# A change to a kernel

A Trainium2 kernel in raw Bass. Each change is traced through the code before it is run; then its result is given, and at the end why.

## The inputs

From the reference program:

~~~python
kernel_name = 'mk_decoder_postln_d1_seqx_r2_d1cd95'
~~~

The reference program's inputs, by name, type and shape:

~~~text
x: float32 [4, 1024, 512]
ctx_1024: float32 [4, 1024, 512]
L0_attn_wq: float32 [512, 1024]
L0_attn_wk: float32 [512, 1024]
L0_attn_wv: float32 [512, 1024]
L0_attn_wo: float32 [1024, 512]
L0_attn_rel_emb: float32 [32, 16]
L0_xattn_Wq: float32 [512, 512]
L0_xattn_bq: float32 [512]
L0_xattn_Wk: float32 [512, 512]
L0_xattn_bk: float32 [512]
L0_xattn_Wv: float32 [512, 512]
L0_xattn_bv: float32 [512]
L0_xattn_Er: float32 [1024, 32]
L0_ffn_Wg: float32 [512, 16]
L0_ffn_bg: float32 [16]
L0_ffn_w1: float32 [16, 512, 512]
L0_ffn_b1: float32 [16, 1]
L0_ffn_w2: float32 [16, 512, 512]
L0_ffn_b2: float32 [16, 1]
L0_ffn_w3: float32 [16, 512, 512]
L0_ffn_b3: float32 [16, 1]
~~~

## The kernel

This version passes the check below. Parts that the changes do not touch are left out, as marked.

~~~python
from contextlib import ExitStack
import numpy as np
import concourse.bass as bass
from concourse import mybir
F32 = mybir.dt.float32
F32R = mybir.dt.float32r
U32 = mybir.dt.uint32
ALU = mybir.AluOpType
ACT = mybir.ActivationFunctionType
AX = mybir.AxisListType
P = 128
S, D = 1024, 512
DC = D // P
ST = S // P
HALF = 512
HEADS = 16
DKV = 64
PAIRS = HEADS // 2
INNER = HEADS * DKV
IC = INNER // P
BUCKETS = 32
LINE = 2 * S
TOEP = 2 * S - P
DH = 32
QUADS = HEADS * DH // P
# ... lines 26 to 30 left out
XV = QUADS * ST
# ... lines 32 to 35 left out
UNITS = [(qd, t, hs) for qd in range(QUADS) for t in range(ST)
         for hs in ([(0, 1, 2, 3)] if t < ST // 2 else [(0, 1), (2, 3)])]
NU = len(UNITS)
FIRST = [sum(len(u[2]) for u in UNITS[:i]) for i in range(NU + 1)]
TURNS = [-(-len(hs) * (t + 1) // 4) for _, t, hs in UNITS]
TURN0 = [sum(TURNS[:i]) for i in range(NU + 1)]
LAST = [max(i for i, u in enumerate(UNITS) if u[:2] == (v // ST, v % ST)) for v in range(XV)]
XSCALE = float(DH) ** -0.5
E, TOPK = 16, 128
EPS = 1e-5
BIG = 3.0e38
EXTRA = 2
# ... lines 48 to 54 stand in the diff
            return nc.dram_tensor(name, shape, F32, kind="Internal").ap()
        lines_d = dram("lines_d", [HEADS, LINE])
        rows_d = dram("rows_d", [HEADS, P, LINE])
        skew_d = dram("skew_d", [XV, HPQ * P * S])
        x2_d = dram("x2_d", [B * S, D])
        y_d = dram("y_d", [B * S, D])
        logit_d = dram("logit_d", [B, E, S])
        def sem(name):
            return ctx.enter_context(nc.semaphore(name))
        psum = ctx.enter_context(nc.psum_tensor("psum", [P, 8, HALF], F32))
        SLOT = [psum[:, 0:2, :].rearrange("p a n -> p (a n)"), psum[:, 2:4, :].rearrange("p a n -> p (a n)")]
        PT = [psum[:, 4, :], psum[:, 5, :]]
        OB = [psum[:, 6, :], psum[:, 7, :]]
        TURN = [psum[:, 4, :], psum[:, 5, :], psum[:, 6, :]]
        OSUM = psum[:, 7, 0:2 * P]
        const_loaded = sem("const_loaded")
# ... lines 71 to 76 stand in the diff
        ct_loaded = sem("ct_loaded")
        w_loaded = sem("w_loaded")
        wx_loaded = [sem(f"wx_loaded{i}") for i in range(QUADS)]
        table_loaded = [sem("table_a_loaded"), sem("table_b_loaded")]
        xt_free = sem("xt_free")
        w_free = sem("w_free")
        wo_free = sem("wo_free")
        ct_free = sem("ct_free")
        table_free = [sem("table_a_free"), sem("table_b_free")]
        q_projected = sem("q_projected")
        k_projected = sem("k_projected")
# ... lines 88 to 106 left out
        q_ready = sem("q_ready")
        k_ready = sem("k_ready")
# ... lines 109 to 116 left out
        max_ready = sem("max_ready")
# ... lines 118 to 127 left out
        x_added = sem("x_added")
        masked = sem("masked")
        x2_ready = sem("x2_ready")
        x2_stored = sem("x2_stored")
        logits_out = sem("logits_out")
        dve_self = sem("dve_self")
        def sbp(name, shape, dt=F32):
            return ctx.enter_context(nc.sbuf_tensor(name, shape, dt))
        ident = sbp("ident", [P, P])
        wg_sb = sbp("wg_sb", [P, DC, E])
# ... lines 138 to 141 left out
        base_sb = sbp("base_sb", [B * E, 1])
        stats = sbp("stats", [P, ST, 6])
# ... lines 144 to 149 left out
        def sb(name, shape, dt=F32):
            return attn.enter_context(nc.sbuf_tensor(name, shape, dt))
        xt = sb("xt", [P, DC, S])
        xr = sb("xr", [P, ST, D])
        wct = sb("wct", [P, DC * S])
        wo_sb = wct[:, :].rearrange("p (c n) -> p c n", c=IC)
        w_all = sb("w_all", [P, WXN])
        w_sb = w_all[:, 0:3 * DC * P].rearrange("p (a c n) -> p a c n", a=3, c=DC)
        table = [sb("table_a", [P, TOEP]), sb("table_b", [P, TOEP])]
# ... lines 159 to 161 left out
        qf, kf, vt = xq[:, 0, :], xk[:, 0, :], xv[:, 0, :, :]
# ... lines 163 to 176 left out
        skw = [big[:, 2 * i:2 * i + 2, :].rearrange("p a n -> p (a n)") for i in range(4)]
        scx = [sc_all[:, 2 * i:2 * i + 2, :].rearrange("p a n -> p (a n)") for i in range(2)]
# ... lines 179 to 186 stand in the diff
        HEAD = (slice(0, DKV), slice(DKV, P))
        rel_sb = sc[0][0:BUCKETS, 0:HEADS]
        onehot_sb = big[0:BUCKETS, 0:2, :].rearrange("p a n -> p (a n)").rearrange("p (c n) -> p c n", c=4)
        line_sb = big[0:HEADS, 2:4, :].rearrange("p a n -> p (a n)").rearrange("p (c n) -> p c n", c=4)
# ... lines 191 to 200 left out
        def probs_t(j):
            h, t = j % 2, j // 2
# ... lines 203 to 250 stand in the diff
                    sp.dma_start(wx_sb[qd], wx[qd]).then_inc(wx_loaded[qd], 16)
                load_wx(0, w_free)
                load_wx(1, table_free[0])
                load_wx(2, table_free[1])
# ... lines 255 to 258 left out
                def load_skewed(u):
                    qd, t, heads = UNITS[u]
                    v, w, nh = qd * ST + t, width(t), len(heads)
                    if u >= 4:
                        sp.wait_ge(max_ready, FIRST[u - 3])
                    sp.wait_ge(rel_stored[v % 3], 16 * (v // 3 + 1))
                    at = skew_d[v, P * w * heads[0] + P - 1:P * w * heads[0] + P]
                    src = bass.AP(tensor=at.tensor, offset=at.offset, ap=[[w - 1, P], [P * w, nh], [1, w]])
# ... lines 267 to 276 left out
                        load_skewed(0)
                        load_skewed(1)
# ... lines 279 to 299 stand in the diff
                        pool.wait_ge(sums_inverted, k + 1)
                        pool.tensor_scalar(sc[k % 4][:, :], sc[k % 4][:, :], pinv[:, k % 4:k % 4 + 1], 1.0,
                                           ALU.mult, ALU.mult).then_inc(probs_scaled, 1)
# ... lines 303 to 310 left out
                def add_output(v):
                    pool.wait_ge(ot_scaled, v + 1)
                    cols = xr[:, v % ST, P * (v // ST):P * (v // ST) + P]
                    pool.tensor_tensor(cols, o_part[:, v % 4, :], cols, ALU.add).then_inc(x_added, 1)
# ... lines 315 to 320 left out
                for i in range(4):
                    pool.sem_inc(skew_loaded[i], -16 * (NU // 4))
        @block.scalar
        def _(act):
            def exp_tile(k, tile, least, total, release=None):
                act.wait_ge(max_ready, k + 1)
# ... lines 327 to 329 left out
                               ).then_inc(probs_ready, 1)
            def root_of_variance():
# ... lines 332 to 354 stand in the diff
                    act.copy(probs_t(j)[:, 0:4, :], TURN[2 * j % 3].rearrange("p (c n) -> p c n", c=4)).then_inc(pt_by_act, 1)
                def store_o(hp, g):
                    act.wait_ge(o_ready, g + 1)
                    act.copy(big[:, bass.ds(hp, 1), QG * g:QG * g + QG].rearrange("p a n -> p (a n)"),
                             OSUM).then_inc(o_free, 1)
                def exponentials(t):
                    for h in range(2):
# ... lines 362 to 364 left out
                        if t == ST - 1:
                            act.sem_inc(table_free[h], 1)
                def soften(hp, more):
# ... lines 368 to 370 left out
                    act.copy(vt[:, 0:4, :], PT[0].rearrange("p (t d) -> p t d", t=4)).then_inc(v_by_act, 1)
# ... lines 372 to 381 left out
                    if more:
                        copy_q()
                    copy_turned(ST - 1, 0)
                    copy_turned(ST - 1, 1)
                    store_o(hp, GROUPS - 1)
# ... lines 387 to 393 stand in the diff
                def copy_block(r):
                    a, qd = BLOCKS[r]
                    act.wait_ge(block_for_act, sum(ON_ACT[:r + 1]))
                    act.activation((xq, xk)[a][:, qd, :], SLOT[r % 2], ACT.Identity,
                                   bias=wx_sb[qd][:, WXN - 2 + a:WXN - 1 + a]).then_inc(block_by_act, 1)
                def copy_rel(qd, j):
                    t, n = CHUNKS[j]
                    v, m = qd * ST + t, min(HALF, width(t) - n)
                    act.wait_ge(rel_for_act, NCH * qd + j + 1)
                    if v >= 3:
                        act.wait_ge(rel_stored[v % 3], 16 * (v // 3))
# ... lines 405 to 411 stand in the diff
                        copy_rel(qd, j)
# ... lines 413 to 417 left out
                def copy_xturned(u, g):
# ... lines 419 to 423 left out
                    act.copy(ptx[v % 2][:, at:at + n], TURN[m % 3][:, 0:n]).then_inc(pt_by_act, 1)
# ... lines 425 to 445 left out
                act.sem_inc(max_ready, -FIRST[NU])
# ... lines 447 to 453 stand in the diff
                ins.then_inc(dve_self, 1)
                dve.wait_ge(dve_self, 1)
                dve.sem_inc(dve_self, -1)
            def normalize_rows():
                for t in range(ST):
                    ins = dve.bn_aggr(mv[:, t, :], stats[:, t, :])
                done(ins)
                dve.tensor_scalar(veps[:, :], mv[:, :, 1], EPS, None, ALU.add).then_inc(var_ready, 1)
# ... lines 462 to 464 left out
                done(dve.tensor_tensor(inv[:, :], inv[:, :], veps[:, :], ALU.mult))
                done(dve.tensor_tensor(root[:, :], root[:, :], inv[:, :], ALU.add))
                done(dve.tensor_scalar(root[:, :], root[:, :], 0.5, None, ALU.mult))
                done(dve.reciprocal(rstd[:, :], root[:, :]))
# ... lines 469 to 486 stand in the diff
                        dve.wait_ge(table_loaded[h], 16)
                        dve.sem_inc(table_loaded[h], -16)
                    dve.wait_ge(scores_ready, k + 1)
                    off = P * (ST - 1 - t)
                    dve.tensor_tensor_reduce(sc[k % 4][:, :], SLOT[h], table[h][:, off:off + S], -1.0,
                                             BIG, ALU.add, ALU.min, nmax[:, k % 4:k % 4 + 1]
                                             ).then_inc(max_ready, 1)
# ... lines 494 to 503 left out
                def add_biases(more):
# ... lines 505 to 513 left out
                    dve.tensor_copy(vt[:, 4:8, :], PT[1].rearrange("p (t d) -> p t d", t=4)).then_inc(v_by_dve, 1)
# ... lines 515 to 525 left out
                    if more:
                        copy_k()
                    copy_turned(ST - 1, 1)
# ... lines 529 to 535 stand in the diff
                dve.wait_ge(xr_loaded, 16)
                dve.sem_inc(xr_loaded, -16)
                for t in range(ST):
                    dve.wait_ge(y_ready, t + 1)
                    done(dve.tensor_tensor(xr[:, t, :], SLOT[t % 2][:, 0:D], xr[:, t, :], ALU.add))
                    dve.sem_inc(y_added, 1)
                    ins = dve.bn_stats(stats[:, t, :], xr[:, t, :])
# ... lines 543 to 549 stand in the diff
                    if a == 1:
                        dve.tensor_scalar(xk[:, qd, :], SLOT[r % 2], wx_sb[qd][:, WXN - 1:WXN], None, ALU.add
                                          ).then_inc(block_by_dve, 1)
                    else:
                        bias = bv_sb[:, P * qd:P * qd + P].rearrange("p (a n) -> p a n", a=1).to_broadcast([P, ST, P])
                        dve.tensor_tensor(xv[:, qd, :, :], SLOT[r % 2].rearrange("p (t n) -> p t n", t=ST), bias,
                                          ALU.add).then_inc(block_by_dve, 1)
                def copy_rel(qd, j):
# ... lines 558 to 562 left out
                    dve.tensor_copy(relb[v % 3][:, 2:4, n:n + m], psum[:, 6:8, 0:m]).then_inc(rel_by_dve, 1)
# ... lines 564 to 586 left out
                def invert_xsums(v):
                    dve.wait_ge(probs_ready, FIRST[LAST[v] + 1])
                    dve.reciprocal(xinv[:, HPQ * v:HPQ * v + HPQ], xsum[:, HPQ * v:HPQ * v + HPQ]
                                   ).then_inc(xsums_inverted, 1)
                def scale_output(v):
                    dve.wait_ge(ot_turned, v + 1)
                    dve.wait_ge(xsums_inverted, v + 1)
                    if v >= 4:
                        dve.wait_ge(x_added, v - 3)
                    scale = xinv[:, HPQ * v:HPQ * v + HPQ].rearrange("p (h a) -> p h a", a=1).to_broadcast([P, HPQ, DH])
                    dve.tensor_tensor(o_part[:, v % 4, :].rearrange("p (h d) -> p h d", h=HPQ),
# ... lines 598 to 604 stand in the diff
                            for i in range(nh * part, nh * part + nh):
                                add_relative(u, i)
                        if 1 <= u < NU + 1:
# ... lines 608 to 611 left out
                        if part == 0:
                            for v in range(XV):
                                if LAST[v] + 1 == u:
# ... lines 615 to 634 stand in the diff
                    ins = dve.tensor_scalar(lg[:, HALF * n:HALF * n + HALF], OB[n][0:E, :], bg_sb[:, 0:1], None,
                                            ALU.add)
                done(ins)
# ... lines 638 to 640 left out
        def _(pe):
            def transpose_rows(between=None):
                for t in range(ST):
# ... lines 644 to 646 left out
                    for c in range(DC):
                        mm = pe.transpose(PT[t % 2][:, P * c:P * c + P], xr[:, t, P * c:P * c + P], ident[:, :])
                    mm.then_inc(pt_for_dve if t % 2 else pt_for_act, 1)
# ... lines 650 to 652 left out
                pe.wait_ge(pt_by_dve, ST // 2)
# ... lines 654 to 676 stand in the diff
                        for c in range(DC):
                            mm = pe.matmul(PT[n][:, P * t:P * t + P], xt[:, c, tok:tok + P],
                                           w_sb[:, 2, c, :], start=(c == 0), stop=(c == DC - 1))
                    mm.then_inc((v_for_act, v_for_dve)[n], 1)
                def score(t):
                    if t == 0:
                        pe.wait_ge(q_ready, 1)
                        pe.sem_inc(q_ready, -1)
                        pe.wait_ge(k_ready, 1)
                        pe.sem_inc(k_ready, -1)
                    else:
                        pe.wait_ge(slot_read, 2 * t)
                    for n in range(2):
                        for h in range(2):
                            mm = pe.matmul(psum[:, 2 * h + n, :], qf[HEAD[h], P * t:P * t + P],
# ... lines 692 to 721 left out
                def attend(more):
# ... lines 723 to 745 left out
                    pe.sem_inc(probs_scaled, -TP)
# ... lines 747 to 754 stand in the diff
                pe.wait_ge(o_free, 2)
# ... lines 756 to 758 left out
                for t in range(ST):
                    if t >= 2:
                        pe.wait_ge(y_added, t - 1)
                    for c in range(IC):
                        mm = pe.matmul(SLOT[t % 2][:, 0:D], big[:, c, P * t:P * t + P], wo_sb[:, c, :],
                                       start=(c == 0), stop=(c == IC - 1))
                    mm.then_inc(y_ready, 1)
# ... lines 766 to 787 left out
                def project_xv(r, t):
                    for c in range(DC):
                        mm = pe.matmul(SLOT[r % 2][:, P * t:P * t + P], ct[:, c, P * t:P * t + P],
                                       wxw[BLOCKS[r][1]][:, 2, c, :], start=(c == 0), stop=(c == DC - 1))
                    return mm
                def first_xv(t):
                    mm = project_xv(1, t)
                    if t == ST - 1:
                        mm.then_inc(block_for_dve, 1)
                def relative(qd, j):
# ... lines 798 to 804 left out
                    for h in range(HPQ):
                        mm = pe.matmul(psum[:, 4 + h, 0:m], xq[DH * h:DH * h + DH, qd, P * t:P * t + P],
                                       er_sb[DH * h:DH * h + DH, S - w + n:S - w + n + m], start=True, stop=True)
# ... lines 808 to 813 stand in the diff
                for part in range(4):
# ... lines 815 to 829 left out
                pe.wait_ge(block_by_dve, len(BLOCKS) - sum(ON_ACT))
# ... lines 831 to 836 stand in the diff
                    if u >= 1:
                        pe.wait_ge(max_ready, FIRST[u])
                    for n in range(0, w, HALF):
                        m = min(HALF, w - n)
                        for i, h in enumerate(heads):
                            at = span(u, i).start + n
                            mm = pe.matmul(SCORES[:, at:at + m], xq[DH * h:DH * h + DH, qd, P * t:P * t + P],
                                           xk[DH * h:DH * h + DH, qd, n:n + m], start=True, stop=True)
                            if n + m == w:
                                mm.then_inc(scores_ready, 1)
# ... lines 847 to 870 left out
                def turn_back(v):
                    pe.wait_ge(ot_copied, v + 1)
                    pe.transpose(OTURNED, ot_sb[:, v % 2, :], ident[:, :]).then_inc(ot_turned, 1)
                for u in range(NU + 4):
                    if u < NU:
                        xscore(u)
                    for part in range(2):
# ... lines 878 to 881 left out
                        for v in range(XV):
                            if part == 0 and LAST[v] + 3 == u:
                                turn_back(v)
                            if part == 1 and LAST[v] + 2 == u:
                                xweigh(v)
# ... lines 887 to 895 stand in the diff
                pe.sem_inc(rel_by_dve, -NCH * QUADS)
# ... lines 897 to 908 stand in the diff
            return ffn.enter_context(nc.sbuf_tensor(name, shape, dt))
        pr = sf("pr", [ROWS, S])
        left = [sf("left0", [ROWS, S]), sf("left1", [ROWS, S])]
# ... lines 912 to 917 left out
        vals = sf("vals", [P, B, E])
        rows = sf("rows", [P, B, E + 1], U32)
        idx_g = sf("idx_g", [P, B], U32)
        idx_s = sf("idx_s", [P, B], U32)
        w_e = [sf(f"w{n + 1}_sb", [P, DC, D]) for n in range(3)]
        tok = sf("tok", [P, B, D])
        tokT = sf("tokT", [P, DC, B * P])
        hid = [sf("hid1", [P, DC, B * P]), sf("hid2", [P, DC, B * P])]
# ... lines 926 to 932 left out
        BANK = [psum[:, i, :] for i in range(8)]
# ... lines 934 to 941 left out
        scattered = [sem(f"scattered{i}") for i in range(B)]
# ... lines 943 to 950 stand in the diff
        fin_loaded = [sem("fin0_loaded"), sem("fin1_loaded")]
# ... lines 952 to 956 left out
        def store_rows(sp, b):
            sp.wait_ge(fin_ready, b + 1)
            sp.dma_start(out[b].rearrange("(t p) d -> p t d", p=P), fin[b % 2][:, :, :]
                         ).then_inc(fin_stored[b % 2], 16)
        @block2.sync
        def _(sp):
            sp.dma_start(pr[:, :], logit_d.rearrange("b e n -> (b e) n")).then_inc(lg_loaded, 16)
            for n in range(2):
                sp.sem_inc(we_free[n], 1)
# ... lines 966 to 983 left out
        def _(pool):
# ... lines 985 to 996 left out
            with pool.Fori(0, E) as e:
# ... lines 998 to 1005 left out
                for b in range(B):
                    pool.indirect_dma_start(y_d, bass.IndirectOffsetOnAxis(ap=idx_s[:, b:b + 1], axis=0),
                                            oute[:, b, :], None, compute_op=ALU.add).then_inc(scattered[b], 16)
# ... lines 1009 to 1011 left out
            for b in range(B):
                pool.wait_ge(gathered[b], 16 * (E + 1))
            pool.sem_inc(experts_done, 1)
        @block2.scalar
        def _(act):
# ... lines 1017 to 1022 stand in the diff
        @block2.vector
        def _(dve):
            def done(ins):
                ins.then_inc(dve_self, 1)
                dve.wait_ge(dve_self, 1)
                dve.sem_inc(dve_self, -1)
            dve.wait_ge(lg_loaded, 16)
            done(dve.tensor_reduce(rmax[:, :], pr[:, :], AX.X, ALU.max))
            dve.tensor_scalar(rmax[:, :], rmax[:, :], -1.0, None, ALU.mult).then_inc(row_max_ready, 1)
# ... lines 1032 to 1042 left out
            dve.memset(rows[:, :, E:E + 1], 0)
            dve.tensor_scalar(row_no[:, :], top_at[:, :], base_sb[:, 0:1], None, ALU.add).then_inc(picked, 1)
            dve.wait_ge(picks_turned, 1)
# ... lines 1046 to 1070 stand in the diff
                f, i = fin[b % 2], b % 2
                dve.wait_ge(fin_loaded[i], 16 * (b // 2 + 1))
                for t in range(ST):
                    ins = dve.bn_stats(fstats[:, i, t, :], f[:, t, :])
                done(ins)
                for t in range(ST):
                    ins = dve.bn_aggr(fmv[:, i, t, :], fstats[:, i, t, :])
                done(ins)
                dve.tensor_scalar(fve[:, i, :], fmv[:, i, :, 1], EPS, None, ALU.add).then_inc(fin_var, 1)
# ... lines 1080 to 1086 left out
                for t in range(ST):
                    ins = dve.tensor_scalar(f[:, t, :], f[:, t, :], fmv[:, i, t, 0:1], finv[:, i, t:t + 1],
# ... lines 1089 to 1092 left out
        def _(pe):
            pe.wait_ge(picked, 1)
# ... lines 1095 to 1133 stand in the diff
    rel = np.arange(-(S - 1), S + 1)
    n, half = np.abs(rel), _BUCKETS // 2
    exact = half // 2
    far = exact + (np.log(np.maximum(n, 1).astype(np.float32) / np.float32(exact))
# ... lines 1138 to 1140 left out
def kernel(**inputs):
# ... lines 1142 to 1145 left out
    def columns(t):
        return t.reshape(nb, S, DC, P).transpose(0, 3, 2, 1).reshape(nb, P, DC * S)
    def chunks(w, groups):
        return w.reshape(DC, P, groups, P).transpose(2, 1, 0, 3)
    wqkv = np.stack([chunks(a[f"attn_w{n}"], PAIRS) for n in "qkv"], 2).reshape(PAIRS, P, 3 * DC * P)
    wx = np.stack([chunks(a[f"xattn_W{n}"].T, QUADS) for n in "qkv"], 2).reshape(QUADS, P, 3 * DC * P)
# ... lines 1152 to 1158 stand in the diff
        row_base=np.repeat(np.arange(nb) * S, E).astype(np.float32)[:, None], ident_in=np.eye(P, dtype=np.float32))
    nc = bacc.Bacc("TRN2", target_bir_lowering=False, num_devices=1)
# ... lines 1161 to 1169 left out
~~~

## The check

Each version is built for the chip and then run in the instruction-level simulator with its race detector on. The run must end, and the outputs must be finite and agree with the reference within bounds. A version can fail by a data race, a semaphore race, a deadlock, NaN or inf, wrong values, a read of memory that it has not written, or a refusal by the build. The simulator fills memory that was never written with NaN and refuses most reads of bytes that still belong to an earlier tile. The race detector takes semaphore waits and drains, with what follows from them, as order. Queue order serves between TensorE's matmuls and transposes, except in the row-tile case below; on another engine it does not order a compute instruction's write after an earlier compute instruction's read, whatever the distance. It also counts as data races, when nothing orders them, two engines on one PSUM bank and 32-partition quadrant, reads included; two matmuls from different row tiles of one tiling mode into one bank and quadrant; and two Pool instructions in which different Q7 cores both read or both write the same 16 partitions, the cores being counted from each operand's start partition. A wait on an engine's compute instruction covers its earlier compute instructions. Most reads of SBUF or PSUM bytes last written under another tensor's name are refused, padding included.

## Change 1, to the kernel above

~~~diff
--- before.py
+++ after.py
@@ -48,7 +48,7 @@
 WXN = 3 * DC * P + EXTRA
 def decoder_layer(nc, x, xT, cT, wqkv, wo, rel, onehot, wx, bv, erT, wg, bg, w1, b1, w2, b2, w3, b3,
                   row_base, ident_in, out):
-    B = x.shape[0]
+    B = out.shape[0]
     ROWS = B * E
     with ExitStack() as ctx:
         def dram(name, shape):
@@ -71,6 +71,9 @@
         line_made = sem("line_made")
         line_copied = sem("line_copied")
         line_stored = sem("line_stored")
+        first_loaded = sem("first_loaded")
+        rows_stored = [sem("rows_stored_first"), sem("rows_stored_rest")]
+        logits_stored = sem("logits_stored")
         xt_loaded = sem("xt_loaded")
         xr_loaded = sem("xr_loaded")
         wo_loaded = sem("wo_loaded")
@@ -179,8 +182,9 @@
         xmax = sb("xmax", [P, HPQ * XV])
         xsum = sb("xsum", [P, HPQ * XV])
         xinv = sb("xinv", [P, HPQ * XV])
-        ot_sb = table[1][:, 0:2 * P].rearrange("p (i n) -> p i n", i=2)
-        o_part = table[1][:, 2 * P:6 * P].rearrange("p (i n) -> p i n", i=4)
+        x2t = wct[:, :].rearrange("p (c n) -> p c n", c=DC)
+        ot_sb = wct[:, 0:2 * P].rearrange("p (i n) -> p i n", i=2)
+        o_part = wct[:, 2 * P:6 * P].rearrange("p (i n) -> p i n", i=4)
         er_sb = sb("er_sb", [P, S])
         bv_sb = sb("bv_sb", [P, D])
         lg = sc[1][0:E, :]
@@ -203,48 +207,52 @@
             return pts[:, 2 * (t // 2 % 2) + h, :, P * (t % 2):P * (t % 2) + P]
         SCORES = psum[:, 0:4, :].rearrange("p a n -> p (a n)")
         OT, OTURNED = psum[:, 7, 0:P], psum[:, 7, P:2 * P]
-        CONSTS = [(ident[:, :], ident_in), (wg_sb[:, :, :], wg.rearrange("(c p) e -> p c e", p=P)),
+        FIRST_CONSTS = [(rel_sb, rel), (onehot_sb, onehot.rearrange("b (c n) -> b c n", c=4)), (ident[:, :], ident_in)]
+        CONSTS = [(wg_sb[:, :, :], wg.rearrange("(c p) e -> p c e", p=P)),
                   (bg_sb[:, :], bg.rearrange("(e a) -> e a", a=1)),
                   (bias1[:, :], b1.rearrange("e a -> a e").to_broadcast([P, E])),
                   (bias2[:, :], b2.rearrange("e a -> a e").to_broadcast([P, E])),
                   (bias3[:, :], b3.rearrange("e a -> a e").to_broadcast([P, E])),
-                  (base_sb[:, :], row_base), (bv_sb[:, :], bv.rearrange("(a d) -> a d", a=1).to_broadcast([P, D])),
-                  (rel_sb, rel), (onehot_sb, onehot.rearrange("b (c n) -> b c n", c=4))] + \
+                  (base_sb[:, :], row_base), (bv_sb[:, :], bv.rearrange("(a d) -> a d", a=1).to_broadcast([P, D]))] + \
                  [(er_sb[DH * i:DH * i + DH, :], erT) for i in range(HPQ)]
         NCONST = 16 * len(CONSTS)
         @block.sync
         def _(sp):
-            with nc.allow_non_contiguous_dma(reason="small constants"):
-                for dst, src in CONSTS:
-                    sp.dma_start(dst, src).then_inc(const_loaded, 16)
-            sp.wait_ge(line_copied, 1)
-            sp.dma_start(lines_d, line_sb.rearrange("h c n -> h (c n)")).then_inc(line_stored, 16)
-            for free in (xt_free, w_free, *table_free):
-                sp.sem_inc(free, 1)
+            def load_xt(i):
+                sp.dma_start(xt[:, :, :], xT[bass.ds(i, 1), :, :].rearrange("a p n -> (a p) n")
+                             .rearrange("p (c n) -> p c n", c=DC)).then_inc(xt_loaded, 16)
+            def load_w(hp):
+                sp.dma_start(w_all[:, 0:3 * DC * P], wqkv[hp]).then_inc(w_loaded, 16)
+            def load_table(hp, i):
+                base = rows_d[2 * hp + i].rearrange("p n -> (p n)")
+                skewed = base[P - 1:P - 1 + P * (LINE - 1)].rearrange("(p n) -> p n", n=LINE - 1)
+                sp.dma_start(table[i][:, :], skewed[:, 0:TOEP]).then_inc(table_loaded[i], 16)
+            for dst, src in FIRST_CONSTS:
+                sp.dma_start(dst, src).then_inc(first_loaded, 16)
+            load_xt(0)
+            load_w(0)
+            sp.wait_ge(rows_stored[0], 16 * 2)
+            for i in range(2):
+                load_table(0, i)
+            for h in range(2, HEADS):
+                sp.dma_start(rows_d[h], lines_d[h:h + 1, :].to_broadcast([P, LINE])).then_inc(rows_stored[1], 16)
             sp.sem_inc(wo_free, 1)
+            sp.sem_inc(logits_stored, 16)
             with sp.Fori(0, B) as b:
-                sp.wait_ge(xt_free, 1)
-                sp.sem_inc(xt_free, -1)
-                sp.dma_start(xt[:, :, :], xT[bass.ds(b, 1), :, :].rearrange("a p n -> (a p) n")
-                             .rearrange("p (c n) -> p c n", c=DC)).then_inc(xt_loaded, 16)
                 sp.dma_start(xr[:, :, :], x[bass.ds(b, 1), :, :].rearrange("a (t p) d -> p (a t) d", p=P)
                              ).then_inc(xr_loaded, 16)
                 sp.wait_ge(wo_free, 1)
                 sp.sem_inc(wo_free, -1)
                 sp.dma_start(wo_sb, wo.rearrange("(c p) n -> p c n", p=P)).then_inc(wo_loaded, 16)
-                with sp.Fori(0, PAIRS) as hp:
+                sp.wait_ge(rows_stored[1], 16 * (HEADS - 2))
+                for hp in range(1, PAIRS):
                     sp.wait_ge(w_free, 1)
                     sp.sem_inc(w_free, -1)
-                    sp.dma_start(w_all[:, 0:3 * DC * P],
-                                 wqkv[bass.ds(hp, 1), :, :].rearrange("a p n -> (a p) n")
-                                 ).then_inc(w_loaded, 16)
-                    sp.wait_ge(line_stored, 16 * (HEADS + 1))
+                    load_w(hp)
                     for i in range(2):
                         sp.wait_ge(table_free[i], 1)
                         sp.sem_inc(table_free[i], -1)
-                        base = rows_d[bass.ds(2 * hp + i, 1), :, :].rearrange("a p n -> a (p n)")
-                        skewed = base[:, P - 1:P - 1 + P * (LINE - 1)].rearrange("a (p n) -> (a p) n", n=LINE - 1)
-                        sp.dma_start(table[i][:, :], skewed[:, 0:TOEP]).then_inc(table_loaded[i], 16)
+                        load_table(hp, i)
                 def load_wx(qd, free):
                     sp.wait_ge(free, 1)
                     sp.sem_inc(free, -1)
@@ -279,21 +287,41 @@
                 sp.wait_ge(rel_stored[2], 16 * len(range(2, XV, 3)))
                 for u in range(2, NU):
                     load_skewed(u)
+                    if u == 8:
+                        sp.wait_ge(xt_free, 1)
+                        sp.sem_inc(xt_free, -1)
+                        load_xt(b + 1)
+                    if u == 10:
+                        sp.wait_ge(w_free, 1)
+                        sp.sem_inc(w_free, -1)
+                        load_w(0)
+                    if u in (12, 14):
+                        sp.wait_ge(table_free[u // 14], 1)
+                        sp.sem_inc(table_free[u // 14], -1)
+                        load_table(0, u // 14)
                 sp.wait_ge(x2_ready, 1)
                 sp.sem_inc(x2_ready, -1)
                 for i in range(3):
                     sp.sem_inc(rel_stored[i], -16 * len(range(i, XV, 3)))
-                for dst in (x2_d, y_d):
+                def store_rows(dst):
                     sp.dma_start(dst[bass.ds(b * S, S), :].rearrange("(t p) d -> p t d", p=P), xr[:, :, :]
                                  ).then_inc(x2_stored, 16)
+                store_rows(x2_d)
                 sp.wait_ge(logits_out, 1)
                 sp.sem_inc(logits_out, -1)
                 sp.dma_start(logit_d[bass.ds(b, 1), :, :].rearrange("a e n -> (a e) n"), lg
-                             ).then_inc(x2_stored, 16)
-                sp.wait_ge(x2_stored, 48)
-                sp.sem_inc(x2_stored, -48)
+                             ).then_inc(logits_stored, 16)
+                store_rows(y_d)
+                sp.wait_ge(x2_stored, 32)
+                sp.sem_inc(x2_stored, -32)
+            sp.wait_ge(logits_stored, 16)
+            for i in range(2):
+                sp.wait_ge(table_loaded[i], 16)
         @block.gpsimd
         def _(pool):
+            with nc.allow_non_contiguous_dma(reason="small constants"):
+                for dst, src in CONSTS:
+                    pool.dma_start(dst, src).then_inc(const_loaded, 16)
             with pool.Fori(0, B) as b:
                 with pool.Fori(0, PAIRS):
                     for k in range(TP):
@@ -332,23 +360,25 @@
                 act.wait_ge(var_ready, 1)
                 act.sem_inc(var_ready, -1)
                 act.activation(root[:, :], veps[:, :], ACT.Sqrt).then_inc(root_ready, 1)
-            def even_transposes():
+            def even_transposes(rows):
                 for t in range(0, ST, 2):
                     act.wait_ge(pt_for_act, t // 2 + 1)
-                    act.copy(xt[:, :, P * t:P * t + P], PT[0].rearrange("p (c n) -> p c n", c=DC)
+                    act.copy(rows[:, :, P * t:P * t + P], PT[0].rearrange("p (c n) -> p c n", c=DC)
                              ).then_inc(pt_by_act, 1)
                 act.sem_inc(pt_for_act, -(ST // 2))
             act.wait_ge(line_made, 1)
-            act.copy(line_sb, psum[0:HEADS, 0:4, :]).then_inc(line_copied, 1)
+            act.copy(line_sb, psum[0:HEADS, 4:8, :]).then_inc(line_copied, 1)
+            def copy_q():
+                act.wait_ge(q_projected, 1)
+                act.sem_inc(q_projected, -1)
+                act.copy(qf[:, :], SLOT[0]).then_inc(q_ready, 1)
+            act.wait_ge(line_copied, 1)
+            act.dma_start(lines_d, line_sb.rearrange("h c n -> h (c n)")).then_inc(line_stored, 16)
             act.wait_ge(line_stored, 16)
-            for h in range(HEADS):
-                act.dma_start(rows_d[h], lines_d[h:h + 1, :].to_broadcast([P, LINE])).then_inc(line_stored, 16)
-            act.wait_ge(const_loaded, NCONST)
+            for h in range(2):
+                act.dma_start(rows_d[h], lines_d[h:h + 1, :].to_broadcast([P, LINE])).then_inc(rows_stored[0], 16)
+            copy_q()
             with act.Fori(0, B):
-                def copy_q():
-                    act.wait_ge(q_projected, 1)
-                    act.sem_inc(q_projected, -1)
-                    act.copy(qf[:, :], SLOT[0]).then_inc(q_ready, 1)
                 def copy_turned(t, h):
                     j = 2 * t + h
                     act.wait_ge(pt_for_act, j + 1)
@@ -387,7 +417,6 @@
                     act.sem_inc(max_ready, -TP)
                     act.sem_inc(pt_for_act, -TP)
                     act.sem_inc(o_ready, -GROUPS)
-                copy_q()
                 with act.Fori(0, PAIRS - 1) as pair:
                     soften(pair, True)
                 soften(PAIRS - 1, False)
@@ -405,7 +434,7 @@
                     act.copy(relb[v % 3][:, 0:2, n:n + m], psum[:, 4:6, 0:m]).then_inc(rel_by_act, 1)
                 root_of_variance()
                 copy_block(0)
-                even_transposes()
+                even_transposes(xt)
                 copy_block(2)
                 for qd in range(QUADS):
                     for j in range(NCH):
@@ -447,7 +476,8 @@
                 act.sem_inc(pt_for_act, -((TURN0[NU] + 1) // 2))
                 act.sem_inc(ot_ready, -XV)
                 root_of_variance()
-                even_transposes()
+                copy_q()
+                even_transposes(x2t)
         @block.vector
         def _(dve):
             def done(ins):
@@ -469,18 +499,20 @@
                 for t in range(ST):
                     dve.tensor_scalar(xr[:, t, :], xr[:, t, :], mv[:, t, 0:1], rstd[:, t:t + 1],
                                       ALU.subtract, ALU.mult).then_inc(norm_ready, 1)
-            def odd_transposes():
+            def odd_transposes(rows):
                 for t in range(1, ST, 2):
                     dve.wait_ge(pt_for_dve, t // 2 + 1)
-                    dve.tensor_copy(xt[:, :, P * t:P * t + P], PT[1].rearrange("p (c n) -> p c n", c=DC)
+                    dve.tensor_copy(rows[:, :, P * t:P * t + P], PT[1].rearrange("p (c n) -> p c n", c=DC)
                                     ).then_inc(pt_by_dve, 1)
                 dve.sem_inc(pt_for_dve, -(ST // 2))
-            dve.wait_ge(const_loaded, NCONST)
+            def copy_k():
+                dve.wait_ge(k_projected, 1)
+                dve.sem_inc(k_projected, -1)
+                dve.tensor_copy(kf[:, :], SLOT[1]).then_inc(k_ready, 1)
+            copy_k()
             with dve.Fori(0, B):
-                def copy_k():
-                    dve.wait_ge(k_projected, 1)
-                    dve.sem_inc(k_projected, -1)
-                    dve.tensor_copy(kf[:, :], SLOT[1]).then_inc(k_ready, 1)
+                dve.wait_ge(logits_stored, 16)
+                dve.sem_inc(logits_stored, -16)
                 def add_bias(t, h):
                     k = 2 * t + h
                     if t == 0:
@@ -529,7 +561,6 @@
                     dve.sem_inc(scores_ready, -TP)
                     dve.sem_inc(probs_ready, -TP)
                     dve.sem_inc(pt_for_dve, -TP)
-                copy_k()
                 with dve.Fori(0, PAIRS - 1):
                     add_biases(True)
                 add_biases(False)
@@ -543,7 +574,8 @@
                 done(ins)
                 dve.sem_inc(y_ready, -ST)
                 normalize_rows()
-                odd_transposes()
+                odd_transposes(xt)
+                dve.wait_ge(const_loaded, NCONST)
                 def copy_block(r):
                     a, qd = BLOCKS[r]
                     dve.wait_ge(block_for_dve, r + 1 - sum(ON_ACT[:r + 1]))
@@ -598,7 +630,13 @@
                                       OTURNED.rearrange("p (h d) -> p h d", h=HPQ), scale, ALU.mult
                                       ).then_inc(ot_scaled, 1)
                 dve.wait_ge(rel_stored[0], 16 * len(range(0, XV, 3)))
-                for u in range(NU + 4):
+                def row_stats(t):
+                    dve.wait_ge(x_added, XV - ST + t + 1)
+                    dve.bn_stats(stats[:, t, :], xr[:, t, :])
+                for u in range(NU + 7):
+                    for t in range(ST):
+                        if LAST[XV - ST + t] + 7 == u:
+                            row_stats(t)
                     for part in range(2):
                         if u < NU:
                             nh = len(UNITS[u][2]) // 2
@@ -615,20 +653,18 @@
                                     invert_xsums(v)
                                 if LAST[v] + 3 == u:
                                     scale_output(v)
-                dve.wait_ge(x_added, XV)
+                done(dve.drain())
                 dve.sem_inc(x_added, -XV)
                 dve.sem_inc(scores_ready, -FIRST[NU])
                 dve.sem_inc(masked, -NU)
                 dve.sem_inc(pt_for_dve, -(TURN0[NU] // 2))
                 dve.sem_inc(ot_turned, -XV)
                 dve.sem_inc(xsums_inverted, -XV)
-                for t in range(ST):
-                    ins = dve.bn_stats(stats[:, t, :], xr[:, t, :])
-                done(ins)
                 normalize_rows()
                 done(dve.drain())
                 dve.sem_inc(x2_ready, 1)
-                odd_transposes()
+                copy_k()
+                odd_transposes(x2t)
                 dve.wait_ge(logits_ready, 1)
                 dve.sem_inc(logits_ready, -1)
                 for n in range(2):
@@ -654,23 +690,27 @@
                 pe.sem_inc(pt_by_act, -(ST // 2))
                 pe.sem_inc(pt_by_dve, -(ST // 2))
                 pe.sem_inc(norm_ready, -ST)
-            pe.wait_ge(const_loaded, NCONST)
+            pe.wait_ge(first_loaded, 16 * len(FIRST_CONSTS))
             for c in range(4):
-                mm = pe.matmul(psum[0:HEADS, c, :], rel_sb, onehot_sb[:, c, :], start=True, stop=True)
+                mm = pe.matmul(psum[0:HEADS, 4 + c, :], rel_sb, onehot_sb[:, c, :], start=True, stop=True)
             mm.then_inc(line_made, 1)
             pe.sem_inc(o_free, 2)
-            with pe.Fori(0, B):
+            def project_next():
                 pe.wait_ge(xt_loaded, 16)
                 pe.sem_inc(xt_loaded, -16)
-                def project_qk(a):
-                    if a == 0:
-                        pe.wait_ge(w_loaded, 16)
-                        pe.sem_inc(w_loaded, -16)
-                    for n in range(2):
-                        for c in range(DC):
-                            mm = pe.matmul(psum[:, 2 * a + n, :], w_sb[:, a, c, :],
-                                           xt[:, c, HALF * n:HALF * n + HALF], start=(c == 0), stop=(c == DC - 1))
-                    mm.then_inc((q_projected, k_projected)[a], 1)
+                project_qk(0)
+                project_qk(1)
+            def project_qk(a):
+                if a == 0:
+                    pe.wait_ge(w_loaded, 16)
+                    pe.sem_inc(w_loaded, -16)
+                for n in range(2):
+                    for c in range(DC):
+                        mm = pe.matmul(psum[:, 2 * a + n, :], w_sb[:, a, c, :],
+                                       xt[:, c, HALF * n:HALF * n + HALF], start=(c == 0), stop=(c == DC - 1))
+                mm.then_inc((q_projected, k_projected)[a], 1)
+            project_next()
+            with pe.Fori(0, B):
                 def project_v(n):
                     for t in range(4):
                         tok = P * (4 * n + t)
@@ -747,8 +787,6 @@
                     pe.sem_inc(pt_by_act, -TP)
                     pe.sem_inc(pt_by_dve, -TP)
                     pe.sem_inc(o_free, -GROUPS)
-                project_qk(0)
-                project_qk(1)
                 with pe.Fori(0, PAIRS - 1):
                     attend(True)
                 attend(False)
@@ -808,6 +846,7 @@
                         if h == 1:
                             mm.then_inc(rel_for_act, 1)
                     mm.then_inc(rel_for_dve, 1)
+                pe.wait_ge(const_loaded, NCONST)
                 pe.wait_ge(ct_loaded, 16)
                 pe.sem_inc(ct_loaded, -16)
                 pe.wait_ge(y_added, ST - 1)
@@ -831,6 +870,8 @@
                 pe.sem_inc(block_by_dve, -(len(BLOCKS) - sum(ON_ACT)))
                 pe.wait_ge(rel_by_act, NCH * QUADS)
                 pe.wait_ge(rel_by_dve, NCH * QUADS)
+                for free in (xt_free, w_free, *table_free):
+                    pe.sem_inc(free, 1)
                 def xscore(u):
                     qd, t, heads = UNITS[u]
                     w = width(t)
@@ -887,9 +928,9 @@
                 pe.sem_inc(pt_by_act, -((TURN0[NU] + 1) // 2))
                 pe.sem_inc(pt_by_dve, -(TURN0[NU] // 2))
                 pe.sem_inc(ot_copied, -XV)
+                pe.wait_ge(max_ready, FIRST[NU])
+                project_next()
                 transpose_rows()
-                for free in (w_free, *table_free, wo_free):
-                    pe.sem_inc(free, 1)
                 pe.sem_inc(probs_ready, -FIRST[NU])
                 pe.sem_inc(ot_scaled, -XV)
                 pe.sem_inc(rel_by_act, -NCH * QUADS)
@@ -897,12 +938,12 @@
                 pe.wait_ge(o_free, 2)
                 for n in range(2):
                     for c in range(DC):
-                        mm = pe.matmul(OB[n][0:E, :], wg_sb[:, c, :], xt[:, c, HALF * n:HALF * n + HALF],
+                        mm = pe.matmul(OB[n][0:E, :], wg_sb[:, c, :], x2t[:, c, HALF * n:HALF * n + HALF],
                                        start=(c == 0), stop=(c == DC - 1))
                 mm.then_inc(logits_ready, 1)
                 pe.wait_ge(logits_copied, 1)
                 pe.sem_inc(logits_copied, -1)
-                pe.sem_inc(xt_free, 1)
+                pe.sem_inc(wo_free, 1)
         attn.close()
         ffn = ExitStack()
         def sf(name, shape, dt=F32):
@@ -943,8 +984,14 @@
         tok_free = sem("tok_free")
         we_loaded = [sem(f"w{n + 1}_loaded") for n in range(3)]
         we_free = [sem(f"w{n + 1}_free") for n in range(3)]
-        bank_full = sem("bank_full")
-        bank_empty = sem("bank_empty")
+        tok_for_act = sem("tok_for_act")
+        tok_for_dve = sem("tok_for_dve")
+        tok_by_act = sem("tok_by_act")
+        tok_by_dve = sem("tok_by_dve")
+        hid_full = sem("hid_full")
+        hid_ready = sem("hid_ready")
+        y_full = sem("y_full")
+        y_taken = sem("y_taken")
         oute_ready = sem("oute_ready")
         oute_free = sem("oute_free")
         experts_done = sem("experts_done")
@@ -1017,6 +1064,14 @@
             act.wait_ge(row_max_ready, 1)
             act.activation(pr[:, :], pr[:, :], ACT.Exp, bias=rmax[:, :], accum_out=rsum[:, :]
                            ).then_inc(row_exp_ready, 1)
+            def copy_tokens():
+                for c in range(0, DC, 2):
+                    act.wait_ge(tok_for_act, c // 2 + 1)
+                    act.copy(tokT[:, c, :], BANK[c][:, 0:B * P]).then_inc(tok_by_act, 1)
+                act.sem_inc(tok_for_act, -(DC // 2))
+            copy_tokens()
+            with act.Fori(0, E):
+                copy_tokens()
             for b in range(B):
                 act.wait_ge(fin_var, b + 1)
                 act.activation(froot[:, b % 2, :], fve[:, b % 2, :], ACT.Sqrt).then_inc(fin_root, 1)
@@ -1046,25 +1101,30 @@
             dve.tensor_copy(rows[:, :, 0:E], BANK[0][:, 0:ROWS].rearrange("p (b e) -> p b e", b=B))
             done(dve.tensor_copy(vals[:, :, :], BANK[1][:, 0:ROWS].rearrange("p (b e) -> p b e", b=B)))
             dve.sem_inc(picks_done, 1)
-            dve.sem_inc(bank_empty, 8)
             NT = B * P
+            def copy_tokens():
+                for c in range(1, DC, 2):
+                    dve.wait_ge(tok_for_dve, c // 2 + 1)
+                    dve.tensor_copy(tokT[:, c, :], BANK[c][:, 0:NT]).then_inc(tok_by_dve, 1)
+                dve.sem_inc(tok_for_dve, -(DC // 2))
+            copy_tokens()
             with dve.Fori(0, E) as e:
-                for c in range(DC):
-                    dve.wait_ge(bank_full, c + 1)
-                    dve.tensor_copy(tokT[:, c, :], BANK[c][:, 0:NT]).then_inc(bank_empty, 1)
                 for layer in range(2):
                     for c in range(DC):
-                        dve.wait_ge(bank_full, DC * (layer + 1) + c + 1)
+                        dve.wait_ge(hid_full, DC * layer + c + 1)
                         src = BANK[4 * (1 - layer) + c][:, 0:NT]
                         dve.tensor_scalar(hid[layer][:, c, :], src, (bias1, bias2)[layer][:, bass.ds(e, 1)], 0.0,
-                                          ALU.add, ALU.max).then_inc(bank_empty, 1)
+                                          ALU.add, ALU.max).then_inc(hid_ready, 1)
+                dve.sem_inc(hid_full, -2 * DC)
                 dve.wait_ge(oute_free, 1)
                 dve.sem_inc(oute_free, -1)
                 for b in range(B):
-                    dve.wait_ge(bank_full, 3 * DC + b + 1)
+                    if b == 2:
+                        copy_tokens()
+                    dve.wait_ge(y_full, b + 1)
                     dve.tensor_scalar(oute[:, b, :], BANK[4 + b], bias3[:, bass.ds(e, 1)],
-                                      vals[:, b, bass.ds(e, 1)], ALU.add, ALU.mult).then_inc(bank_empty, 1)
-                dve.sem_inc(bank_full, -(3 * DC + B))
+                                      vals[:, b, bass.ds(e, 1)], ALU.add, ALU.mult).then_inc(y_taken, 1)
+                dve.sem_inc(y_full, -B)
                 done(dve.drain())
                 dve.sem_inc(oute_ready, 1)
             for b in range(B):
@@ -1095,39 +1155,59 @@
             pe.transpose(BANK[0][:, 0:ROWS], row_no[:, :], ident[0:ROWS, 0:ROWS])
             pe.transpose(BANK[1][:, 0:ROWS], top[:, :], ident[0:ROWS, 0:ROWS]).then_inc(picks_turned, 1)
             NT = B * P
-            with pe.Fori(0, E) as e:
+            def turn_tokens(e):
                 for b in range(B):
                     pe.wait_ge(gathered[b], 16 * (e + 1))
                 for c in range(DC):
-                    pe.wait_ge(bank_empty, c + 1)
                     for b in range(B):
                         mm = pe.transpose(BANK[c][:, P * b:P * b + P], tok[:, b, P * c:P * c + P], ident[:, :])
-                    mm.then_inc(bank_full, 1)
-                for layer in range(2):
-                    src = (tokT, hid[0])[layer]
-                    for o in range(DC):
-                        pe.wait_ge(bank_empty, DC * (layer + 1) + o + 1)
+                    mm.then_inc((tok_for_act, tok_for_dve)[c % 2], 1)
+            turn_tokens(0)
+            pe.sem_inc(y_taken, B)
+            with pe.Fori(0, E) as e:
+                for o in range(DC):
+                    pe.wait_ge(y_taken, o + 1)
+                    if o == 0:
+                        pe.wait_ge(we_loaded[0], 16)
+                        pe.sem_inc(we_loaded[0], -16)
+                    for c in range(DC):
                         if o == 0:
-                            pe.wait_ge(bank_empty, 8 + DC * (layer + 1))
-                            pe.wait_ge(we_loaded[layer], 16)
-                            pe.sem_inc(we_loaded[layer], -16)
-                            pe.sem_inc((tok_free, we_free[0])[layer], 1)
-                        for c in range(DC):
-                            mm = pe.matmul(BANK[4 * (1 - layer) + o][:, 0:NT], w_e[layer][:, c, P * o:P * o + P],
-                                           src[:, c, :], start=(c == 0), stop=(c == DC - 1))
-                        mm.then_inc(bank_full, 1)
-                    if layer == 0:
-                        pe.sem_inc(we_free[2], 1)
-                pe.wait_ge(bank_empty, 8 + 3 * DC)
-                pe.sem_inc(we_free[1], 1)
+                            pe.wait_ge((tok_by_act, tok_by_dve)[c % 2], c // 2 + 1)
+                        mm = pe.matmul(BANK[4 + o][:, 0:NT], w_e[0][:, c, P * o:P * o + P], tokT[:, c, :],
+                                       start=(c == 0), stop=(c == DC - 1))
+                    mm.then_inc(hid_full, 1)
+                    if o == 0:
+                        pe.sem_inc(tok_free, 1)
+                        pe.sem_inc(tok_by_act, -(DC // 2))
+                        pe.sem_inc(tok_by_dve, -(DC // 2))
+                pe.sem_inc(y_taken, -B)
+                pe.sem_inc(we_free[2], 1)
+                for o in range(DC):
+                    if o == 0:
+                        pe.wait_ge(we_loaded[1], 16)
+                        pe.sem_inc(we_loaded[1], -16)
+                    for c in range(DC):
+                        if o == 0:
+                            pe.wait_ge(hid_ready, c + 1)
+                        mm = pe.matmul(BANK[o][:, 0:NT], w_e[1][:, c, P * o:P * o + P], hid[0][:, c, :],
+                                       start=(c == 0), stop=(c == DC - 1))
+                    mm.then_inc(hid_full, 1)
+                    if o == 0:
+                        pe.sem_inc(we_free[0], 1)
                 pe.wait_ge(we_loaded[2], 16)
                 pe.sem_inc(we_loaded[2], -16)
                 for b in range(B):
                     for c in range(DC):
+                        if b == 0:
+                            pe.wait_ge(hid_ready, DC + c + 1)
                         mm = pe.matmul(BANK[4 + b], hid[1][:, c, P * b:P * b + P], w_e[2][:, c, :],
                                        start=(c == 0), stop=(c == DC - 1))
-                    mm.then_inc(bank_full, 1)
-                pe.sem_inc(bank_empty, -(3 * DC + B))
+                    mm.then_inc(y_full, 1)
+                    if b == 0:
+                        pe.sem_inc(we_free[1], 1)
+                        pe.sem_inc(hid_ready, -2 * DC)
+                    if b == 1:
+                        turn_tokens(e + 1)
         ffn.close()
 _BUCKETS, _FAR = 32, 128
 def _bucket_of_distance():
@@ -1152,7 +1232,7 @@
     bx = np.stack([a[f"xattn_b{n}"].reshape(QUADS, P) for n in "qk"], 2)
     wx = np.concatenate([wx, bx], 2)
     arrays = dict(
-        x=a["x"], xT=columns(a["x"]), cT=columns(a["ctx_1024"]), wqkv=wqkv, wo=a["attn_wo"],
+        x=a["x"], xT=np.concatenate([columns(a["x"]), np.zeros((1, P, DC * S), np.float32)]), cT=columns(a["ctx_1024"]), wqkv=wqkv, wo=a["attn_wo"],
         rel=a["attn_rel_emb"], onehot=_bucket_of_distance(), wx=wx, bv=a["xattn_bv"], erT=a["xattn_Er"].T,
         wg=a["ffn_Wg"], bg=a["ffn_bg"], w1=a["ffn_w1"], b1=a["ffn_b1"], w2=a["ffn_w2"], b2=a["ffn_b2"],
         w3=a["ffn_w3"], b3=a["ffn_b3"],
~~~

### Trace

1. Hunks in order.
 - B is taken from `out`; xT gains a zero batch on the host.
 - New semaphores first_loaded, rows_stored[2], logits_stored.
 - x2t views all of wct; ot_sb and o_part move from table[1] to wct columns 0:768.
 - Constants are split: FIRST_CONSTS on sync, CONSTS on gpsimd. The sync prologue loads xt, w and both tables, then rows 2..15.
 - In the loop, xt/w/table loads for b+1 sit at u = 8, 10, 12, 14. logit_d is stored under logits_stored.
 - Scalar: even_transposes takes its target, line_sb is copied from banks 4:8, copy_q is hoisted and repeated at the loop end.
 - Vector: the same for copy_k and odd_transposes; a logits_stored wait at loop top; row_stats is interleaved.
 - TensorE: project_next before the loop and at its end; frees move after the relative part; wo_free goes last.
 - MoE: bank_full and bank_empty are split into eight semaphores; token transposes for e+1 run inside expert e.

2. Prologue. `rel_sb` is in sc[0], onehot in big[0:2], line_sb in big[2:4]. TensorE waits first_loaded 48, then writes psum[0:16, 4..7]. It goes on to project_next into banks 0-3. Scalar reads banks 4:8 after line_made, so no bank is shared. `act.wait_ge(line_copied, 1)` guards the lines_d DMA, line_stored 16 guards the row copies. Sync reads lines_d for rows 2..15 after rows_stored[0] reaches 32, which follows line_stored. The tables of pair 0 read rows 0 and 1, both covered by the 32.

3. Does any later write overwrite onehot or line_sb while still in use? Big's first writes come from store_o on scalar, after line_stored. sc[0] is first written by add_bias(0,0), after score, which TensorE issues after the line matmul; scores_ready carries the line matmul. Banks 4,5 are written by project_v: does TensorE wait for scalar's copy of banks 4:8? score(0) waits q_ready, which copy_q increments after line_copied on the same engine. Whether project_v precedes score in attend is in omitted lines 723-745; v goes to PT, banks 4 and 5. The second matmul batch of the first pair may be ordered by an unseen wait. Copy_q is behind the line copy, so any wait on q_ready closes it; the attend order is not printed, so this stays unproven.

4. Semaphore balance of w_free. Loads in batch b: load_w(0) earlier, then hp 1..7 each wait w_free once (7), load_wx(0, w_free) one, u==10 one: 9 per batch. Releases: formerly one initial plus one at batch end; 8 pairs plus load_wx made 9 consumptions with 1 from the end and 8 in attend. Now attend gives 8 (one per pair), pe.sem_inc at the relative end gives 1: 9. The initial one is dropped because the first load is unconditional. The same holds for the tables: 7 + 1 load_wx + 1 = 9 against 8 + 1. xt_free: one consumption at u==8, one increment per batch. Its earlier use ended the loop.

5. Table[0] and table[1] hold wx 1 and 2 for the cross projections. The frees come after rel_by_act and rel_by_dve totals, and all block matmuls precede on TensorE. `pe.sem_inc` does not itself wait for matmuls, but TensorE waits rel_by_dve = NCH*QUADS, and those copies follow the last relative matmul, so every earlier matmul is complete. The bias columns `wx_sb[qd][:, WXN-2+a]` are read by copy_block; act and dve readers are covered by block_by_act/block_by_dve or by later rel copies. wx_sb[3] and w_sb share nothing printed beyond wx 0-2.

6. xt reloaded at u==8: readers of xt are first-part blocks (xq from normalized rows), done before the frees. Since x2t now lies in wct, the final transposes no longer write xt. Good: xt keeps batch b+1 data for project_next and project_v.

7. wct: wo_sb, then relb[1], then ot_sb/o_part, then x2t. ot_sb writes come after weigh; ct (in pts, not in wct) is last read by the xv projections, before block_by_dve. Scalar or vector writing ot_sb follows TensorE's xweigh, later in order than those waits. x2t writers: even_transposes over columns `rows[:, :, P*t...]`, t=0 covering 0:128 of ot_sb, whose last reader is turn_back before transpose_rows on TensorE; pt_for_act follows. o_part 256:768 is last read by Pool add_output; vector waited x_added XV through row_stats(7), and norm_ready after it gates the transposes, so pt_for_act follows. wo load: wo_free is incremented after logits_copied, which follows the logits matmuls reading x2t. wo then overwrites wct. Ordered.

8. row_stats: `x_added >= XV-ST+t+1` with XV=32, so 25..32 in order. Slot u = LAST+7, with scale_output at LAST+3, so x_added v is produced earlier. LAST[31] = NU-1, so u = NU+6, inside range(NU+7). `ALU.add` on Pool waits only ot_scaled. scale_output(v) waits x_added v-3: no cycle. xr columns of row t in all four quads are added by v=t, 8+t, 16+t, 24+t, in order. `done(dve.drain())` orders stats before bn_aggr.

9. The loop over u to NU+7 also passes u ≥ NU+4 through the `part` body. The guards `u < NU`, `1 <= u < NU + 1`, LAST equalities hold; omitted lines 608-611 are inside the guard. No trip beyond NU+3 acts on them.

10. project_next at batch end writes banks 0-3 after max_ready FIRST[NU]; SCORES lives in banks 0-3 and max_ready marks vector's reads. Are scores also read by scalar's exponentials? That tile is unseen, but xscore(u) itself reuses the banks after max_ready only. But act resets `max_ready, -FIRST[NU]` at the end of its u loop: could the reset land before pe's wait? Act's reset needs its exponentials and ot work done, which include pt_by_act and ot copies, not the TensorE wait itself. After ot_copied XV, TensorE issues turn_back(31) at u = NU+2, then still ends its loop at NU+3, executes sem_incs, and only then waits `max_ready >= FIRST[NU]`.

11. The reset's neighbours: `act.sem_inc(max_ready, -FIRST[NU])` sits at line 445, among omitted lines 425-445 and 447-453. Act's last action may be copying ot(31) at LAST+3. Nothing printed makes act wait for TensorE's new wait. Formerly TensorE's last max_ready wait was `FIRST[u]` for u=NU-1, strictly before the weighing that act awaits. Sync's `max_ready FIRST[u-3]` for u ≤ NU-1 is likewise early. What follows line 445 is `pt_for_act` and `ot_ready` decrements, then root_of_variance, whose wait on var_ready comes either at 447-453's end: `act.sem_inc(ot_ready, -XV)` then `root_of_variance()`. Thus var_ready, a late gate, is after the reset.

12. Does anything before line 445 order it after TensorE's wait? A gate would have to be a TensorE signal issued after that wait: project_next's q_projected or transposes' pt_for_act. Both are consumed by copy_q and even_transposes, printed after the reset. 13. Timing of the two. Scalar copies ot(31), raising ot_copied to 32, and next reaches the reset of max_ready. TensorE needs ot_copied = 32 to issue turn_back(31) at u = NU+2, then passes the trip u = NU+3 and the decrements of pt_by_act, pt_by_dve and ot_copied before it waits. Scalar's path is the shorter, so max_ready is already back at 0 when TensorE asks for FIRST[NU]. FIRST[NU] is 128 (32 quad-rows of 4 heads). The next increments of max_ready come from add_bias of batch b+1, which need score, behind this TensorE wait. TensorE stops; vector at copy_k, scalar at copy_q or root_of_variance, and sync at logits_out stop behind it. If the reset were slower, wait and clear would still be unordered, a semaphore race.

14. MoE, briefly. y_taken starts at B and gates banks 4..7 by `o + 1`. turn_tokens(e+1) at b==1 writes banks 0-3 after `hid_ready` 8, so layer-2 reads are done. Vector copies tokens at b==2, before y_full 3. The gathered total 16*(E+1) agrees with turn_tokens(E). No fault found there.

15. Forecast: the deciding place is `pe.wait_ge(max_ready, FIRST[NU])` against scalar's clear. On the likely schedule the clear lands first and the wait can never be met, so a hang is expected at the end of batch 0; the semaphore race is the runner-up. The unseen scalar lines before the clear leave some doubt.

Verdict before the run: it deadlocks (chance of passing: 22 in 100).

### Result

The version deadlocked.

~~~text
DeadlockException: Deadlock detected!
simulate(): machine quiescent with 17 timeline(s) still parked — deadlock:
  core 0 I-1657: parked on SemWait { wait: SyncWait { sync_type: semaphore, id: 125, ant_name: Some("q_projected"), wait_mode: sem_ge_imm, wait_value: Some(1), wait_reg: None }, receive_overhead_ns: 4 }
  core 0 I-2951: parked on SemWait { wait: SyncWait { sync_type: semaphore, id: 126, ant_name: Some("k_projected"), wait_mode: sem_ge_imm, wait_value: Some(1), wait_reg: None }, receive_overhead_ns: 11 }
  core 0 I-435: parked on SemWait { wait: SyncWait { sync_type: semaphore, id: 176, ant_name: Some("logits_out"), wait_mode: sem_ge_imm, wait_value: Some(1), wait_reg: None }, receive_overhead_ns: 0 }
  core 0 I-473: parked on SemWait { wait: SyncWait { sync_type: semaphore, id: 157, ant_name: Some("sums_inverted"), wait_mode: sem_ge_imm, wait_value: Some(1), wait_reg: None }, receive_overhead_ns: 35 }
[cut]
~~~

## Trying a fix

Steps 10 to 13 found it: `q_projected`, `k_projected` and `logits_out` are parked behind TensorE's `max_ready` wait; its own line is likely in the cut part. The repair needs only the order after vector's reads, which `ot_copied` 32 likely carries through scalar's exponentials, so the wait goes.

~~~diff
--- before.py
+++ after.py
@@ -929,5 +929,4 @@
                 pe.sem_inc(pt_by_dve, -(TURN0[NU] // 2))
                 pe.sem_inc(ot_copied, -XV)
-                pe.wait_ge(max_ready, FIRST[NU])
                 project_next()
                 transpose_rows()
~~~

With no TensorE wait after scalar's clear, project_next can run and raise both projected counts. Scalar waits for every maximum before its exponentials, and its last output copy comes later; turn_back(31) waits for that copy, so banks 0 to 3 are already read. The risk is a left-out line that breaks this chain, or a race in banks 4 and 5 (step 3) or in the later expert phase, which this run never reached. Chance of passing: 80 in 100.

The patched version passed the check.

The run confirms that the removed wait held the kernel; the patched version was not run on a chip. Deleting it cures the hang: no wait is left to race with scalar's clear, the change keeps its early `project_next()`, and no overlap is given up. The try guessed that left-out lines carry vector's reads to `ot_copied`; the pass supports this but does not print the chain. By the printed lines, moving scalar's clear behind its `copy_q()` would also order it after TensorE's wait, since `q_projected` is raised behind that wait; this was not run.

## Why change 1 failed

The rule, from the code: a wait above a semaphore's value is never met if every later increment lies behind it. Before the change TensorE's last wait on `max_ready` was the one for `FIRST[NU - 1]` in `xscore(NU - 1)`, ahead of the weighing that scalar's last output copy needs, so scalar's clear came after it. A chip would hang too if the clear lands first, as the Trainium skill's hang page lists unsatisfiable semaphore waits; not run.

The trace in hindsight. The forecast was right. Steps 10 to 13 decided it. Step 11 misreads the listing: the clear is line 446, not 445 (step 12 rests on the same reading), and lines 447 to 453 are not left out but stand in the diff; its argument does not depend on this. Step 13 left scalar at `copy_q` or `root_of_variance`; the result settles it as `copy_q`. The alternative semaphore race belongs to the same wait, which the patched version lacks. Steps 3, 4, 5, 9, 10 and 11, among others, leaned on left-out lines; the deadlocked run settles the doubts of steps 3 and 11, and the patched version, with only that wait removed, closes that of step 10 as far as the check goes.

To carry over. When a wait on a counting semaphore is added near the end of a loop body, find the engine that subtracts the total back and check that its clear is ordered after the new wait.
